# A change to a kernel

A Trainium2 kernel in raw Bass. Each change is traced through the code before it is run; then its result is given, and at the end why.

## The inputs

The reference program's inputs, by name, type and shape:

~~~text
x: float32 [128, 128, 256]
ctx_1024: float32 [128, 128, 256]
L0_attn_W_qkv: float32 [256, 768]
L0_attn_b_qkv: float32 [768]
L0_attn_W_proj: float32 [256, 256]
L0_attn_b_proj: float32 [256]
L0_xattn_Wi_w: float32 [8, 768]
L0_xattn_Wi_b: float32 [8]
L0_xattn_Wf_w: float32 [8, 768]
L0_xattn_Wf_b: float32 [8]
L0_xattn_gn_w: float32 [256]
L0_xattn_gn_b: float32 [256]
L0_ffn_W1: float32 [1024, 256]
L0_ffn_b1: float32 [1024]
L0_ffn_W2: float32 [256, 1024]
L0_ffn_b2: float32 [256]
L0_ffn_scale: float32 []
~~~

## The kernel

This version passes the check below. Parts that the changes do not touch are left out, as marked.

~~~python
from contextlib import ExitStack
import math
import numpy as np
import concourse.bass as bass
from concourse import mybir
F32 = mybir.dt.float32
BF16 = mybir.dt.bfloat16
F32R = mybir.dt.float32r
ACT = mybir.ActivationFunctionType
ALU = mybir.AluOpType
AX_X = mybir.AxisListType.X
P = 128
D = 256
S = 128
G = 4
N = G * S
KD = D // P
HID = 1024
KH = HID // P
HEADS = 8
HD = D // HEADS
R = 4
CB = 4
U = D // CB
EXTRA = CB * R
WD = D + EXTRA
EPS = 1e-5
SCALE = (D // 16) ** -0.5
TAU = math.sqrt(HD)
LN_TAU = math.log(TAU)
HI_ACT = 4
LO_POOL = 5
CLAMP = 1e12
BANDS = (-math.log(9.0), -math.log(3.0), math.log(17.0 / 3.0), math.log(19.0))
EXP_SET = "natural_log_exp_and_others"
class Counter:
    def __init__(self, handle, per, base=0):
        self.h, self.per, self.base = handle, per, base
    def at(self, it, k):
        return it * self.per + (self.base + k)
class Chain(Counter):
    def start(self, it):
        self.it, self.k = it, 0
    def link(self, eng, ins):
        self.k += 1
        ins.then_inc(self.h, 1)
        eng.wait_ge(self.h, self.at(self.it, self.k))
    def mark(self, ins):
        self.k += 1
        ins.then_inc(self.h, 1)
        return self.k
    def upto(self, *marks):
        return self.at(self.it, max(marks))
    def end(self):
        assert self.k == self.per, (self.k, self.per)
def build(nc, x, ctx_in, W_qkv, b_qkv, W_proj, b_proj, Wi_w, Wi_b, Wf_w, Wf_b, gn_w, gn_b,
          W1, b1, W2, b2, scale, out):
    NG = x.shape[0] // G
    STEPS = NG + 2
    LAST = STEPS - 1
    ctx = ExitStack()
    with ctx:
        def sb(name, shape, dt=F32):
            return ctx.enter_context(nc.sbuf_tensor(name, shape, dt))
        def sem(name):
            return ctx.enter_context(nc.semaphore(name))
        opened = []
        def per_step(name, per, base=None):
            c = Counter(sem(name), per, 1 if base is None else base)
            if base is None:
                opened.append(c)
            return c
        ident = sb("ident", [P, P])
# ... lines 74 to 84 left out
        WgT = sb("WgT", [P, 4, 32])
        gbias = sb("gbias", [P, 1])
        W1h = sb("W1h", [P, KD, HID], F32R)
        W1l = sb("W1l", [P, KD, HID], F32R)
        W2h = sb("W2h", [P, KH, WD], F32R)
        W2l = sb("W2l", [P, KH, WD], F32R)
        pick = sb("pick", [96, 32], BF16)
# ... lines 92 to 98 left out
        lntau = sb("lntau", [P, 1])
# ... lines 100 to 111 left out
        PT = sb("PT", [P, N])
        pxT = sb("pxT", [P, KD, N])
        x2 = sb("x2", [P, G, D])
        xn2 = sb("xn2", [P, G, D])
# ... lines 116 to 131 left out
        em = sb("em", [P, P])
        emT = sb("emT", [P, 32])
        dx = [qT[:, i, :] for i in range(2)]
        C = sb("C", [P, HEADS, P])
        HS = sb("HS", [P, 3 * P])
        HT = sb("HT", [P, 2, 3 * P])
# ... lines 138 to 145 left out
        Ng = sb("Ng", [P, G, D])
        x3 = xg
        xn3 = xn2
        xn3T = sb("xn3T", [P, KD, N])
        xn3h = sb("xn3h", [P, KD, N], F32R)
        xn3l = sb("xn3l", [P, KD, N], F32R)
        Z = sb("Z", [P, KD, G, 32])
        Eraw = sb("Eraw", [G * R, HID])
        Et = sb("Et", [P, HID], F32R)
        Tt = sb("Tt", [P, N], F32R)
        Ev = sb("Ev", [P, G, D])
        gs = sb("gs", [P, EXTRA])
        gsT = sb("gsT", [P, S])
        hh = sb("hh", [P, KH, N], F32R)
        hl = sb("hl", [P, KH, N], F32R)
# ... lines 161 to 169 left out
        def bank(name):
            return ctx.enter_context(nc.psum_tensor(name, [P, 512], F32))
        TAB = [bank("TA"), bank("TB")]
        UAB = [bank("UA"), bank("UB")]
        DD = bank("DD")
        QQ = bank("QQ")
        PV = bank("PV")
        GT = bank("GT")
        UP = [PV, TAB[1]] + UAB + [QQ, GT]
        w1n = [xn3T[:, :, :].rearrange("p a b -> p (a b)").rearrange("p (q d) -> p q d", q=4), vc[:, :, :]]
        w2n = [t[:, :, :].rearrange("p a b -> p (a b)") for t in (ctxT, qT)]
        stage = qpad[:, :, :, :].rearrange("p a b c -> p (a b c)")
        wn = stage[:, 0:1536].rearrange("p (k e) -> p k e", k=KD)
        wT = stage[:, 1536:3072].rearrange("p (w k d) -> p w k d", w=3, k=KD)
        wp = stage[:, 3072:3584].rearrange("p (k o) -> p k o", k=KD)
        bB = stage[:, 3584:4096].rearrange("p (w k n) -> p w k n", w=2, k=KD)
        bcol = sb("bcol", [P, 6])
        wgn = xn1T[:, 0, :].rearrange("p n -> p n")
        wg3 = xn2T[:, :, :].rearrange("p a b -> p (a b)")[0:16, 0:3 * D]
        bp_b = sc[:, 0:D]
        w1p = [t[:, 2 * j:2 * j + 2, :].rearrange("p a b -> p (a b)") for t in (Ng, ot) for j in range(2)]
        w2p = [C[:, 4 * j:4 * j + 4, :].rearrange("p a b -> p (a b)") for j in range(2)] + [pxT[:, j, :] for j in range(2)]
        s_load = sem("weights_loaded")
        s_zero = sem("zeroed")
        s_idz = sem("ident_step")
        s_set_pe = sem("setup_pe")
        s_set_v = sem("setup_dve")
        s_pre_a = sem("first_log")
        x_loaded = per_step("x_loaded", 16, 16)
        ctx_loaded = per_step("ctx_loaded", 16, 16)
        qpad_loaded = per_step("qpad_loaded", 8 * 16)
        e_loaded = per_step("e_loaded", R * 16, R * 16)
        ev_loaded = per_step("ev_loaded", R * G * 16)
        stored = per_step("stored", 16)
        xn1T_mm = per_step("xn1T_mm", 2, 2)
        ctxT_mm = per_step("ctxT_mm", 2, 2)
        xn2T_mm = per_step("xn2T_mm", 2, 2)
# ... lines 207 to 273 left out
        fill_ok = per_step("fill_ok", G)
        hl_ok = per_step("hl_ok", LO_POOL)
        ng_ok = per_step("ng_ok", G)
        v_chain = Chain(sem("dve_step"), 49)
        a_chain = Chain(sem("act_step"), 6)
        x_g = x.rearrange("(g b) s d -> g s b d", b=G)
        c_g = ctx_in.rearrange("(g b) s d -> g s b d", b=G)
        o_g = out.rearrange("(g b) s d -> g s b d", b=G)
        row = lambda a: a.rearrange("(o n) -> o n", o=1).broadcast_to([P, a.shape[0]])
        block = ctx.enter_context(nc.Block())
        @block.sync
        def _(sp):
            def load(dst, src):
                sp.dma_start(dst, src, allow_slow_non_contiguous=True).then_inc(s_load, 16)
            sp.dma_start(xin[:, :, :], x_g[0]).then_inc(x_loaded.h, 16)
            load(wn, W_qkv.rearrange("(k p) e -> p k e", p=P))
            load(wp, W_proj.rearrange("(k p) o -> p k o", p=P))
            load(bcol[:, :], b_qkv.rearrange("(n p) -> p n", p=P))
            load(bp_b, row(b_proj))
            load(wg3[0:8, :], Wi_w)
            load(wg3[8:16, :], Wf_w)
            for i in range(KD):
                load(w1n[i], W1[i * (HID // 2):(i + 1) * (HID // 2), :].rearrange("(q p) d -> p q d", p=P))
                load(w2n[i], W2[i * P:(i + 1) * P, :])
            for c in range(CB):
                load(b1c[64 * (c % 2):64 * (c % 2) + 64, c // 2:KH:2],
                     b1.rearrange("(r u c) -> u r c", r=R, c=CB)[:, :, c])
            load(gnw_b[:, :], row(gn_w))
            load(gnb_b[:, :], row(gn_b))
            load(b2_b[:, :], row(b2))
            load(sc_b[:, :], row(scale))
            sp.dma_start(ctxn[:, :, :], c_g[0]).then_inc(ctx_loaded.h, 16)
            sp.wait_ge(s_zero, 1)
            for b in range(G):
                for t, w in enumerate((Wi_b, Wf_b)):
                    load(gbias[32 * b + 8 * t:32 * b + 8 * t + 8, 0:1], w.rearrange("(n o) -> n o", o=1))
            sp.wait_ge(s_set_v, SETUP_V)
            def e_rows(it):
                sp.wait_ge(xn_ok[2].h, xn_ok[2].at(it, 1))
                sp.wait_ge(adapter_ok.h, adapter_ok.at(it, 1))
                for r in range(R):
                    sp.dma_start(Eraw[r::R, r * D:(r + 1) * D], xn3[1 + 2 * r:2 + 2 * r, :, :])\
                      .then_inc(e_loaded.h, 16)
            e_rows(-1)
            def ev_rows(it):
                sp.wait_ge(adapt_mm.h, adapt_mm.at(it, 0))
                for r in range(R):
                    for b in range(G):
                        sp.dma_start(Ev[r:R * CB:R, b, r * U:(r + 1) * U],
                                     xn3[9 + 2 * r:10 + 2 * r, b, :].rearrange("o (c u) -> o c u", c=CB))\
                          .then_inc(ev_loaded.h, 16)
            def step(it, nxt, cur, f):
                def q_rows(c):
                    for r in range(4):
                        sp.dma_start(qpad[32 * r:32 * r + 32, c, r, :], xn2T[32 * r:32 * r + 32, c, :])\
                          .then_inc(qpad_loaded.h, 16)
                sp.wait_ge(qk_mm.h, qk_mm.at(it, 0))
                sp.wait_ge(xn2T_ok.h, xn2T_ok.at(it, 0))
                q_rows(0)
                q_rows(1)
                ev_rows(it)
                sp.wait_ge(xb_ok.h, xb_ok.at(it, 1))
                sp.dma_start(xin[:, :, :], x_g[nxt]).then_inc(x_loaded.h, 16)
                sp.wait_ge(ctxT_mm.h, ctxT_mm.at(it, 0))
                sp.wait_ge(vc_ok.h, vc_ok.at(it, 1))
                sp.dma_start(ctxn[:, :, :], c_g[cur]).then_inc(ctx_loaded.h, 16)
                e_rows(it)
                sp.wait_ge(ot_ok.h, ot_ok.at(it, G))
                sp.dma_start(o_g[f], ot[:, :, :]).then_inc(stored.h, 16)
            for it in range(2):
                step(it, min(it + 1, NG - 1), it, 0)
            with sp.Fori(2, NG - 1) as it:
                step(it, it + 1, it, it - 2)
            for it in range(NG - 1, LAST):
                step(it, NG - 1, min(it, NG - 1), it - 2)
            ev_rows(LAST)
            sp.wait_ge(ot_ok.h, ot_ok.at(LAST, G))
            sp.dma_start(o_g[NG - 1], ot[:, :, :]).then_inc(stored.h, 16)
            sp.wait_ge(x_loaded.h, x_loaded.at(LAST, 0))
            sp.wait_ge(e_loaded.h, e_loaded.at(LAST, 0))
            sp.wait_ge(ctx_loaded.h, ctx_loaded.at(LAST, 0))
            sp.wait_ge(stored.h, stored.at(STEPS, 0))
        @block.gpsimd
        def _(pool):
            for c in opened:
                pool.sem_inc(c.h, 1)
            for t in (x2, xn2, x3, Z, Tt, Eraw, Et, Ev, gsT, em, W2h, W2l, WgT, gbias):
                flat = t[tuple([slice(None)] * len(t.shape))]
                last = pool.memset(flat.bitcast(F32) if t in (Et, Tt, W2h, W2l) else flat, 0.0)
            last.then_inc(s_idz, 1)
            pool.memset(ident[:, :], 0.0)
            pool.memset(sel_i[:, :], 0.0)
            pool.memset(ident_h[:, :], 0.0)
            pool.memset(later[:, :], 0.0)
            pool.memset(sel_f[:, :], 0.0)
            pool.memset(sel_nf[:, :], 0.0)
            pool.memset(pick[:, :], 0.0)
            pool.memset(onehot[:, :, :], 0.0).then_inc(s_idz, 1)
            pool.wait_ge(s_idz, 2)
            pool.affine_select(out=ident[:, :], in_=ident[:, :], compare_op=ALU.not_equal, fill=1.0,
                               base=0, pattern=[[-1, P]], channel_multiplier=1)
            for t, base, val in ((sel_i, 0, 1.0), (sel_f, -8, 1.0), (sel_nf, -8, -1.0)):
                v = t[:, :].rearrange("p (b h) -> p b h", b=G)
                pool.affine_select(out=v, in_=v, compare_op=ALU.not_equal, fill=val, base=base,
                                   pattern=[[-32, G], [-1, 8]], channel_multiplier=1)
            pool.affine_select(out=pick[0:32, :], in_=pick[0:32, :], compare_op=ALU.not_equal, fill=1.0,
                               base=0, pattern=[[-1, 32]], channel_multiplier=1)
            pool.affine_select(out=ident_h[:, :], in_=ident_h[:, :], compare_op=ALU.not_equal, fill=1.0,
                               base=0, pattern=[[-1, P]], channel_multiplier=1)
            pool.affine_select(out=later[:, :], in_=later[:, :], compare_op=ALU.is_ge, fill=-1e30,
                               base=0, pattern=[[1, P]], channel_multiplier=-1)
            pool.memset(onehot[:, 0:4, 0:1], 1.0)
            pool.memset(onehot[:, 4:8, 1:2], 1.0)
            pool.memset(ones[:, :], 1.0)
            pool.memset(lntau[:, :], LN_TAU).then_inc(s_zero, 1)
            pool.wait_ge(s_load, 16 * LOADS)
            pool.wait_ge(s_set_v, SETUP_V)
            def fill(it, b):
                if b == 0:
                    pool.wait_ge(xn3l_ok.h, xn3l_ok.at(it, 2))
                pool.wait_ge(down_mm.h, down_mm.at(it, b))
                unit = ones[:, 0:2 * R].rearrange("p (k r) -> p k r", k=2)
                for w, xt in ((W2h, xn3h), (W2l, xn3l)):
                    for c in range(CB):
                        ins = pool.tensor_tensor(w[:, 2 * c:2 * c + 2, D + R * c:D + R * c + R],
                                                 xt[:, :, b * S + 10:b * S + 10 + 2 * R:2].bitcast(F32), unit, ALU.mult)
                ins.then_inc(fill_ok.h, 1)
            def step(it, last=False):
                pool.wait_ge(x3_ok.h, x3_ok.at(it, 0))
                pool.wait_ge(stored.h, stored.at(it, 0))
                pool.tensor_tensor(ot[:, :, :], x3[:, :, :], b2_b[:, :].unsqueeze(1).broadcast_to([P, G, D]),
                                   ALU.add).then_inc(xf_ok.h, 1)
                if not last:
                    pool.wait_ge(x2_ok.h, x2_ok.at(it, 0))
                    pool.wait_ge(xn_ok[2].h, xn_ok[2].at(it, 0))
                    pool.wait_ge(xf_ok.h, xf_ok.at(it, 1))
                    pool.tensor_tensor(xg[:, :, :], x2[:, :, :], gnb_b[:, :].unsqueeze(1).broadcast_to([P, G, D]),
                                       ALU.add).then_inc(xg_ok.h, 1)
                fill(it, 0)
                for hc in range(LO_POOL):
                    pool.wait_ge(h_ok.h, h_ok.at(it, hc + 1))
                    if hc >= HI_ACT:
                        pool.wait_ge(hi_ok.h, hi_ok.at(it, hc - HI_ACT + 1))
                    pool.tensor_tensor(hl[:, hc, :], hraw[hc % 4], hh[:, hc, :].bitcast(F32), ALU.subtract)\
                        .then_inc(hl_ok.h, 1)
                if not last:
                    pool.wait_ge(x_loaded.h, x_loaded.at(it, 0))
                    pool.wait_ge(xn_ok[1].h, xn_ok[1].at(it, 0))
                    pool.wait_ge(xg_ok.h, xg_ok.at(it, 1))
                    pool.tensor_tensor(x2[:, :, :], xin[:, :, :], cvp[:, :].unsqueeze(1).broadcast_to([P, G, D]),
                                       ALU.add).then_inc(xb_ok.h, 1)
                    pool.wait_ge(hmean_ok.h, hmean_ok.at(it, 0))
                    pool.wait_ge(pv_mm.h, pv_mm.at(it, 0))
                    pool.tensor_tensor(vc[:, :, :].rearrange("p b (h d) -> p (b h) d", h=HEADS),
                                       ctxn[:, :, :].rearrange("p b (h d) -> p (b h) d", h=HEADS),
                                       hmean[:, :].unsqueeze(2).broadcast_to([P, G * HEADS, HD]),
                                       ALU.subtract).then_inc(vc_ok.h, 1)
                fill(it, 1)
                def weigh(b):
                    pool.wait_ge(HT_ok.h, HT_ok.at(it, b + 1))
                    pool.tensor_tensor(Ng[:, b, :], HT[:, b % 2, 0:D], gnw_b[:, :], ALU.mult).then_inc(ng_ok.h, 1)
                fill(it, 2)
                if not last:
                    for b in range(G):
                        weigh(b)
                fill(it, 3)
            with pool.Fori(0, LAST) as it:
                step(it)
            step(LAST, last=True)
        @block.scalar
        def _(act):
            a = a_chain
            def ln_root(i, it):
                act.wait_ge(ve_ok[i].h, ve_ok[i].at(it, 1))
                a.link(act, act.activation(lv[i][:, :], ve[i][:, :], ACT.Ln))
                act.activation(rs0[i][:, :], lv[i][:, :], ACT.Exp, scale=-0.5).then_inc(rs0_ok[i].h, 1)
# ... lines 450 to 453 left out
            act.activation(rs0[0][:, :], lv[0][:, :], ACT.Exp, scale=-0.5).then_inc(rs0_ok[0].h, 1)
            act.wait_ge(s_set_v, SETUP_V)
            def evac(it, mm, ok, banks, dst, free):
                for c in range(KD):
                    act.wait_ge(mm.h, mm.at(it, c + 1))
                    if c == 0:
                        for f in free:
                            act.wait_ge(f.h, f.at(it, f.per))
                    act.activation(dst[:, c, :], banks[c][:, :], ACT.Copy).then_inc(ok.h, 1)
            def evac_xn1T(it):
                evac(it, xn1T_mm, xn1T_ok, TAB, xn1T, [score_mm])
            def evac_xn2T(it):
                evac(it, xn2T_mm, xn2T_ok, TAB, xn2T, [gate_mm, qpad_loaded])
            def evac_ctxT(it):
                evac(it, ctxT_mm, ctxT_ok, [QQ, DD], ctxT, [qk_mm])
            def evac_qT(it, m):
                act.wait_ge(qT_mm.h, qT_mm.at(it, m + 1))
                act.wait_ge(score_mm.h, score_mm.at(it, 1))
                act.wait_ge(c_ok.h, c_ok.at(it, 2 * G))
                act.activation(qT[:, m, :], TAB[m][:, :], ACT.Identity, bias=cq[:, m:m + 1]).then_inc(qT_ok.h, 1)
# ... lines 474 to 477 left out
            evac_qT(-1, 1)
            def step(it, last=False):
                a.start(it)
                for c in range(KD):
# ... lines 482 to 505 left out
                act.wait_ge(t_ok.h, t_ok.at(it, 2))
                act.activation(Tt[96:112, :], Tt[64:80, :].bitcast(F32), ACT.Copy).then_inc(adapter_ok.h, 1)
                for hc in range(KH):
                    act.wait_ge(up_mm.h, up_mm.at(it, hc + 1))
# ... lines 510 to 517 left out
                def gsT_copy(b):
                    act.wait_ge(gsT_mm.h, gsT_mm.at(it, b + 1))
                    act.activation(gsT[0:EXTRA, :], GT[0:EXTRA, 0:S], ACT.Copy).then_inc(gsT_ok.h, 1)
                if last:
                    for b in range(G):
# ... lines 523 to 525 left out
                def dexp(b, hf):
                    act.wait_ge(d_mm.h, d_mm.at(it, 2 * b + hf + 1))
                    act.wait_ge(c_ok.h, c_ok.at(it, max(2 * b + hf - 1, 0)))
                    act.activation(dx[hf], DD[:, :], ACT.Exp)\
                        .then_inc(dexp_ok.h, 1)
                def hs(b):
                    act.wait_ge(pv_mm.h, pv_mm.at(it, b + 1))
                    act.activation(HS[:, :], PV[:, 0:3 * P], ACT.Copy).then_inc(HS_ok.h, 1)
                def ht(b):
                    act.wait_ge(ht_mm.h, ht_mm.at(it, b + 1))
                    if b == 0:
                        act.wait_ge(x3_ok.h, x3_ok.at(it, 0))
                    elif b >= 2:
                        act.wait_ge(ng_ok.h, ng_ok.at(it, b - 1))
                        act.wait_ge(hred_ok.h, hred_ok.at(it, b - 1))
                    act.activation(HT[:, b % 2, :], PV[:, 0:3 * P], ACT.Copy).then_inc(HT_ok.h, 1)
                    act.wait_ge(HT_ok.h, HT_ok.at(it, b + 1))
                    act.wait_ge(hred_ok.h, hred_ok.at(it, b))
                    act.activation(sq[:, :], HT[:, b % 2, 0:D], ACT.Square).then_inc(sq_ok.h, 1)
# ... lines 545 to 550 left out
                act.wait_ge(md_ok.h, md_ok.at(it, 1))
                act.activation(em[0:32, :], em[0:32, :], ACT.Exp, scale=-1.0, bias=lntau[0:32, :]).then_inc(em_ok.h, 1)
                dexp(0, 1)
                act.wait_ge(PT_mm.h, PT_mm.at(it, 1))
# ... lines 555 to 588 left out
            with act.Fori(0, LAST) as it:
                step(it)
            step(LAST, last=True)
        @block.vector
        def _(dve):
            v = v_chain
            setup = [0]
            def done(ins):
                setup[0] += 1
                ins.then_inc(s_set_v, 1)
                dve.wait_ge(s_set_v, setup[0])
            def ln_stats(i, X, link):
                for b in range(G):
                    ins = dve.bn_stats(stat[i][:, b, :], X[:, b, :])
                link(ins)
                ln_moments(i, link)
            def ln_moments(i, link):
                even, odd = stat[i][:, :, 0:3], stat[i][:, :, 3:6]
                dve.tensor_tensor(mean[i][:, :], even[:, :, 1], odd[:, :, 1], ALU.add)
                dve.tensor_tensor(half_gap[i][:, :], even[:, :, 1], odd[:, :, 1], ALU.subtract)
                link(dve.tensor_tensor(ve[i][:, :], even[:, :, 2], odd[:, :, 2], ALU.add))
                dve.tensor_scalar(mean[i][:, :], mean[i][:, :], 0.5, None, ALU.mult)
                dve.tensor_scalar(ve[i][:, :], ve[i][:, :], 1.0 / D, EPS, ALU.mult, ALU.add)
                link(dve.scalar_tensor_tensor(half_gap[i][:, :], half_gap[i][:, :], 0.25, half_gap[i][:, :],
                                              ALU.mult, ALU.mult))
                dve.tensor_tensor(ve[i][:, :], ve[i][:, :], half_gap[i][:, :], ALU.add).then_inc(ve_ok[i].h, 1)
            def ln_scale(i, link):
                link(dve.tensor_tensor(nt[i][:, :], rs0[i][:, :], rs0[i][:, :], ALU.mult))
                link(dve.tensor_tensor(nt[i][:, :], nt[i][:, :], ve[i][:, :], ALU.mult))
                link(dve.tensor_scalar(nt[i][:, :], nt[i][:, :], -0.5, 1.5, ALU.mult, ALU.add))
                link(dve.tensor_tensor(rs[i][:, :], nt[i][:, :], rs0[i][:, :], ALU.mult))
            def ln_apply(i, X, Xn):
                for b in range(G):
                    src, dst = X[:, b, :], Xn[:, b, :]
                    if i == 2:
                        src = src.rearrange("p (u c) -> p c u", c=CB)
                        dst = dst.rearrange("p (c u) -> p c u", c=CB)
                    ins = dve.tensor_scalar(dst, src, mean[i][:, b:b + 1], rs[i][:, b:b + 1], ALU.subtract, ALU.mult)
                ins.then_inc(xn_ok[i].h, 1)
            dve.wait_ge(x_loaded.h, 16)
            ln_stats(0, xin, done)
            dve.wait_ge(rs0_ok[0].h, 1)
            ln_scale(0, done)
            ln_apply(0, xin, xn1)
            dve.wait_ge(s_zero, 1)
            dve.wait_ge(s_load, 16 * LOADS)
            done(dve.tensor_copy(pick[32:64, :], pick[0:32, :]))
            done(dve.tensor_copy(pick[64:96, :], pick[0:32, :]))
            done(dve.tensor_copy(bB, bcol[:, 2:6].rearrange("p (w k) -> p w k", w=2).unsqueeze(3)
                                 .broadcast_to([P, 2, KD, P])))
            done(dve.tensor_tensor(wgn[0:16, 0:D], wg3[:, D:2 * D], wg3[:, 2 * D:3 * D], ALU.add))
            for i in range(4):
                done(dve.tensor_copy(
                    w1p[i].rearrange("p (q c u) -> p q c u", q=4, c=2),
                    w1n[i % 2].rearrange("p q (u c) -> p q c u", c=CB)[:, :, 2 * (i // 2):2 * (i // 2) + 2, :]))
                for o in range(KD):
                    done(dve.tensor_copy(w2p[i][:, o * D:(o + 1) * D].rearrange("p (c u) -> p c u", c=CB),
                                         w2n[o][:, i * D:(i + 1) * D].rearrange("p (u c) -> p c u", c=CB)))
            n = 0
            for w in range(3):
                n += 1
                dve.wait_ge(s_set_pe, n)
                done(dve.tensor_copy(wT[:, w, :, :].rearrange("p k d -> p (k d)"), TAB[w % 2][:, :]))
            for k in range(KD):
                n += 1
                dve.wait_ge(s_set_pe, n)
                done(dve.tensor_copy(A_w[:, k, :], UAB[k][:, 0:D]))
            for k in range(KD):
                n += 1
                dve.wait_ge(s_set_pe, n)
                done(dve.tensor_copy(Wvp[:, k, :], UAB[k][:, 0:D]))
            n += 1
            dve.wait_ge(s_set_pe, n)
            done(dve.tensor_scalar(wrow[:, :], DD[:, 0:D], SCALE, None, ALU.mult))
            done(dve.tensor_tensor(cvp[:, :], DD[:, D:2 * D], bp_b, ALU.add))
            done(dve.tensor_copy(cq[:, :], QQ[:, 0:KD]))
            done(dve.tensor_scalar(c0[:, :], QQ[:, KD:KD + 1], SCALE, None, ALU.mult))
            n += 1
            dve.wait_ge(s_set_pe, n)
            done(dve.tensor_copy(WgT[:, :, 0:16], PV[:, 0:64].rearrange("p (k n) -> p k n", k=4)))
            for i in range(4):
                n += 1
                dve.wait_ge(s_set_pe, n)
                half = slice((i % 2) * 512, (i % 2) * 512 + 512)
                src = TAB[i % 2][:, :].rearrange("p (r u c) -> p r u c", r=2, c=CB)
                hi, lo = (w[:, i // 2, half].rearrange("p (r c u) -> p r u c", r=2, c=CB) for w in (W1h, W1l))
                done(dve.tensor_copy(hi, src))
                done(dve.tensor_tensor(lo, src, hi.bitcast(F32), ALU.subtract))
            for i in range(4):
                n += 1
                dve.wait_ge(s_set_pe, n)
                src = TAB[i % 2][:, :].rearrange("p (k o) -> p k o", k=2)
                done(dve.tensor_copy(W2h[:, 2 * i:2 * i + 2, 0:D], src))
                done(dve.tensor_tensor(W2l[:, 2 * i:2 * i + 2, 0:D], src, W2h[:, 2 * i:2 * i + 2, 0:D].bitcast(F32),
                                       ALU.subtract))
            done(dve.memset(stage, 0.0))
            def value_means(it, link):
                dve.wait_ge(ctx_loaded.h, ctx_loaded.at(it, 16))
                dve.wait_ge(vc_ok.h, vc_ok.at(it, 1))
                link(dve.tensor_reduce(hmean[:, :], ctxn[:, :, :].rearrange("p b (h d) -> p (b h) d", h=HEADS),
                                       AX_X, ALU.add))
                dve.tensor_scalar(hmean[:, :], hmean[:, :], 1.0 / HD, None, ALU.mult).then_inc(hmean_ok.h, 1)
            def row_terms(it, link):
                dve.wait_ge(sc_ok.h, sc_ok.at(it, 1))
                for b in range(G):
                    product = (sc, band_a)[b // 2][:, (b % 2) * D:(b % 2) * D + D]
                    ins = dve.tensor_tensor_reduce(product, xn1[:, b, :], wrow[:, :], 1.0, 0.0, ALU.mult, ALU.add,
                                                   rowterm[:, b:b + 1])
                link(ins)
                dve.tensor_scalar(rowterm[:, :], rowterm[:, :], c0[:, 0:1], None, ALU.add).then_inc(rowterm_ok.h, 1)
            value_means(-1, done)
            row_terms(-1, done)
            assert setup[0] == SETUP_V, setup[0]
            def step(it, last=False):
                v.start(it)
                link = lambda ins: v.link(dve, ins)
                if not last:
                    dve.wait_ge(gate_mm.h, gate_mm.at(it, 1))
                    dve.tensor_scalar(gate[:, :], GT[:, 0:P], gbias[:, 0:1], None, ALU.add).then_inc(gate_ok.h, 1)
                dve.wait_ge(xn3T_ok.h, xn3T_ok.at(it, 2))
                for b in range(G):
# ... lines 710 to 717 left out
                dve.wait_ge(up_mm.h, up_mm.at(it, 0))
                dve.tensor_copy(Et[0:16, :], Eraw[:, :]).then_inc(e_ok.h, 1)
                dve.wait_ge(e_ok.h, e_ok.at(it, 1))
                dve.tensor_tensor(Et[32:48, :], Eraw[:, :], Et[0:16, :].bitcast(F32), ALU.subtract)\
                   .then_inc(e_ok.h, 1)
                if not last:
                    dve.wait_ge(lnsig_ok.h, lnsig_ok.at(it, 1))
                    link(dve.scalar_tensor_tensor(lsig[:, :], gate[:, :], 0.0, gabs[:, :], ALU.min, ALU.subtract))
# ... lines 726 to 728 left out
                for b in range(G):
                    cols = slice(b * S, (b + 1) * S)
                    ins = dve.tensor_scalar(Tt[0:16, cols], GT[32 * b:32 * b + 16, 0:S], sc_b[0:16, 0:1], None, ALU.mult)
                ins.then_inc(t_ok.h, 1)
                dve.wait_ge(t_ok.h, t_ok.at(it, 1))
                for b in range(G):
                    cols = slice(b * S, (b + 1) * S)
                    ins = dve.scalar_tensor_tensor(Tt[64:80, cols], GT[32 * b:32 * b + 16, 0:S], sc_b[0:16, 0:1],
                                                   Tt[0:16, cols].bitcast(F32), ALU.mult, ALU.subtract)
                ins.then_inc(t_ok.h, 1)
                if not last:
# ... lines 740 to 761 left out
                    neg = v.mark(dve.tensor_scalar(am[:, 1, :], am[:, 1, :], -1.0, None, ALU.mult))
                    dve.tensor_scalar(em[0:32, :], em[0:32, :], -25.0, None, ALU.max).then_inc(md_ok.h, 1)
                    dve.wait_ge(v.h, v.upto(band))
                    scores = v.mark(dve.scalar_tensor_tensor(y[:, :], band_a[:, :], 0.1, sc[:, :], ALU.max, ALU.mult))
# ... lines 766 to 772 left out
                    dve.wait_ge(v.h, v.upto(top))
                    dve.tensor_scalar(nmx[:, :], nmx[:, :], -1.0, None, ALU.mult).then_inc(y_ok.h, 1)
                    dve.wait_ge(v.h, v.upto(rest))
                    link(dve.tensor_copy(am2[:, :, :], amr[:, :, :]))
# ... lines 777 to 786 left out
                def g_out(b):
                    dve.wait_ge(down_mm.h, down_mm.at(it, b + 1))
                    dve.wait_ge(gsT_mm.h, gsT_mm.at(it, b))
                    dve.tensor_scalar(gs[:, :], UAB[b % 2][:, D:WD], sc_b[:, 0:1], None, ALU.mult)\
                        .then_inc(gs_ok.h, 1)
                def o_out(b):
                    dve.wait_ge(adapt_mm.h, adapt_mm.at(it, b + 1))
                    if b == 0:
                        dve.wait_ge(xf_ok.h, xf_ok.at(it, 1))
                    dve.tensor_tensor(ot[:, b, :], UAB[b % 2][:, 0:D], ot[:, b, :], ALU.add).then_inc(ot_ok.h, 1)
# ... lines 797 to 803 left out
                def weigh_qk(b, hf):
                    k = 2 * b + hf
                    dve.wait_ge(dexp_ok.h, dexp_ok.at(it, k + 1))
                    dve.wait_ge(qk_mm.h, qk_mm.at(it, k + 1))
                    dve.wait_ge(pv_mm.h, pv_mm.at(it, b))
                    dve.tensor_tensor(C[:, 4 * hf:4 * hf + 4, :].rearrange("p h i -> p (h i)"),
                                      dx[hf], QQ[:, :], ALU.mult)\
                        .then_inc(c_ok.h, 1)
                def head_sums(b):
                    dve.wait_ge(HT_ok.h, HT_ok.at(it, b + 1))
                    cd = cden[:, 8 * b:8 * b + 8].rearrange("p (e g) -> p e g", e=2)
                    sums = HT[:, b % 2, D:D + P].rearrange("p (g e) -> p e g", g=4)[:, 0:2, :]
                    link(dve.scalar_tensor_tensor(cd, sums, -1.0,
                                                  emT[:, 8 * b:8 * b + 8].rearrange("p (e g) -> p e g", e=2),
                                                  ALU.mult, ALU.max))
                    dve.tensor_tensor(cd, cd, sums, ALU.max)
                    dve.wait_ge(sq_ok.h, sq_ok.at(it, b + 1))
                    dve.tensor_reduce(v32[:, 8 * b:8 * b + 8], sq[:, :].rearrange("p (h d) -> p h d", h=HEADS),
                                      AX_X, ALU.add).then_inc(hred_ok.h, 1)
# ... lines 823 to 882 left out
                dve.wait_ge(v.h, v.upto(normed))
                dve.tensor_tensor(x3[:, :, :], Ng[:, :, :], xg[:, :, :], ALU.add).then_inc(x3_ok.h, 1)
                dve.wait_ge(x3_ok.h, x3_ok.at(it, 1))
                for b in range(G):
                    ins = dve.bn_stats(stat[2][:, b, :], x3[:, b, :])
                link(ins)
                g_out(3)
# ... lines 890 to 892 left out
                dve.wait_ge(xn2T_mm.h, xn2T_mm.at(it, 2))
                ln_apply(2, x3, xn3)
                o_out(2)
                o_out(3)
                v.end()
            with dve.Fori(0, LAST) as it:
                step(it)
            step(LAST, last=True)
        @block.tensor
        def _(pe):
            def transposes(it, src, banks, mm, waits, chunks=range(KD)):
                for w, k in waits:
                    pe.wait_ge(w.h, w.at(it, k))
                for c in chunks:
                    for b in range(G):
                        ins = pe.transpose(banks[c][:, b * S:(b + 1) * S], src[:, b, c * P:(c + 1) * P], ident[:, :])
                    ins.then_inc(mm.h, 1)
            def turn_xn1(it):
                transposes(it, xn1, TAB, xn1T_mm, [(xn_ok[0], 1), (x2_ok, G)])
            def turn_xn2(it, c):
                transposes(it, xn2, TAB, xn2T_mm, [(xn_ok[1], 1), (xn1T_ok, 2)], [c])
            def turn_ctx(it):
                transposes(it, ctxn, [QQ, DD], ctxT_mm, [(ctx_loaded, 16), (dexp_ok, 2 * G), (c_ok, 2 * G)])
            def project_q(it, m, k):
                pe.wait_ge(xn2T_ok.h, xn2T_ok.at(it, m + 1))
                ins = pe.matmul(TAB[m][:, :], A_w[:, k, m * P:(m + 1) * P], xn1T[:, k, :],
                                start=(k == 0), stop=(k == 1))
                if k == 1:
                    ins.then_inc(qT_mm.h, 1)
            pe.wait_ge(s_zero, 1)
            pe.wait_ge(s_load, 16 * LOADS)
            for w in range(3):
                if w == 2:
                    pe.wait_ge(s_set_v, V_WT)
                for ec in range(KD):
                    for kd in range(KD):
                        ins = pe.transpose(TAB[w % 2][:, ec * D + kd * P:ec * D + kd * P + P],
                                           wn[:, kd, w * D + ec * P:w * D + ec * P + P], ident[:, :])
                ins.then_inc(s_set_pe, 1)
            pe.wait_ge(s_set_v, V_WT + 2)
            for k in range(KD):
                for ec in range(KD):
                    ins = pe.matmul(UAB[k][:, 0:D], wT[:, 0, ec, k * P:(k + 1) * P], wT[:, 1, ec, :],
                                    start=(ec == 0), stop=(ec == 1))
                ins.then_inc(s_set_pe, 1)
            for k in range(KD):
                pe.wait_ge(s_set_v, V_WT + 3 + k)
                for ec in range(KD):
                    ins = pe.matmul(UAB[k][:, 0:D], wT[:, 2, ec, k * P:(k + 1) * P], wp[:, ec, :],
                                    start=(ec == 0), stop=(ec == 1))
                ins.then_inc(s_set_pe, 1)
            for ec in range(KD):
                pe.matmul(DD[:, 0:D], bB[:, 0, ec, :], wT[:, 0, ec, :], start=(ec == 0), stop=(ec == 1))
            for ec in range(KD):
                pe.matmul(DD[:, D:2 * D], bB[:, 1, ec, :], wp[:, ec, :], start=(ec == 0), stop=(ec == 1))
            for m in range(KD):
                for ec in range(KD):
                    pe.matmul(QQ[:, m:m + 1], wT[:, 1, ec, m * P:(m + 1) * P], bcol[:, ec:ec + 1],
                              start=(ec == 0), stop=(ec == 1))
            for ec in range(KD):
                ins = pe.matmul(QQ[:, KD:KD + 1], bB[:, 0, ec, :], bcol[:, ec:ec + 1], start=(ec == 0), stop=(ec == 1))
            ins.then_inc(s_set_pe, 1)
            for k in range(4):
                src = wg3[0:16, k * P:(k + 1) * P] if k < 2 else wgn[0:16, (k - 2) * P:(k - 1) * P]
                ins = pe.transpose(PV[:, 16 * k:16 * k + 16], src, ident[0:16, 0:16])
            ins.then_inc(s_set_pe, 1)
            for i in range(4):
                pe.wait_ge(s_set_v, V_TAB + 2 * i)
                for q in range(4):
                    src = w1p[i][:, q * P:(q + 1) * P]
                    ins = pe.transpose(TAB[i % 2][:, q * P:(q + 1) * P], src, ident[:, :])
                ins.then_inc(s_set_pe, 1)
            for i in range(4):
                pe.wait_ge(s_set_v, V_TAB + 8 + 2 * i)
                for kk in range(2):
                    for oc in range(KD):
                        src = w2p[i][:, oc * D + kk * P:oc * D + kk * P + P]
                        ins = pe.transpose(TAB[i % 2][:, kk * D + oc * P:kk * D + oc * P + P], src, ident[:, :])
                ins.then_inc(s_set_pe, 1)
            pe.wait_ge(s_set_v, SETUP_V)
            turn_xn1(-1)
            turn_xn2(-1, 0)
            turn_xn2(-1, 1)
            turn_ctx(-1)
            for m in range(KD):
                for k in range(KD):
                    project_q(-1, m, k)
            def step(it, last=False):
                pe.wait_ge(gsT_ok.h, gsT_ok.at(it, 0))
                pe.wait_ge(xn2T_ok.h, xn2T_ok.at(it, 0))
                pe.wait_ge(ctxT_ok.h, ctxT_ok.at(it, 0))
                if not last:
                    for k in range(4):
                        src = xn2T if k < 2 else ctxT
                        for b in range(G):
                            ins = pe.matmul(GT[32 * b:32 * b + 32, 0:S], WgT[:, k, :], src[:, k % 2, b * S:(b + 1) * S],
                                            start=(k == 0), stop=(k == 3))
                    ins.then_inc(gate_mm.h, 1)
                transposes(it, xn3, [QQ, DD], xn3T_mm, [(xn_ok[2], 0)])
                pe.wait_ge(qT_ok.h, qT_ok.at(it, 0))
                if not last:
                    for b in range(G):
                        for k in range(KD):
                            ins = pe.matmul(TAB[0][:, b * S:(b + 1) * S], qT[:, k, b * S:(b + 1) * S],
                                            xn1T[:, k, b * S:(b + 1) * S], start=(k == 0), stop=(k == 1))
                    ins.then_inc(score_mm.h, 1)
                if not last:
                    pe.wait_ge(gate_ok.h, gate_ok.at(it, 1))
                pe.wait_ge(z_ok.h, z_ok.at(it, 1))
# ... lines 1002 to 1022 left out
                def up_adapter(hc):
                    if hc == 0:
                        pe.wait_ge(adapter_ok.h, adapter_ok.at(it, 1))
                    pe.matmul(UP[hc % 6][:, :], Et[:, hc * P:(hc + 1) * P], Tt[:, :], start=False, stop=True)\
                      .then_inc(up_mm.h, 1)
                for hc in range(3):
                    up(hc)
                if not last:
                    pe.wait_ge(csum_ok.h, csum_ok.at(it, 1))
                    pe.matmul(DD[0:32, 0:P], sel_i[:, :], gate[:, :], start=True, stop=False)
                    pe.matmul(DD[0:32, 0:P], sel_nf[:, :], csum[:, :], start=False, stop=True)
                    pe.matmul(DD[0:32, P:2 * P], sel_f[:, :], csum[:, :], start=True, stop=True).then_inc(sel_mm.h, 1)
                up(3)
                up(4)
# ... lines 1037 to 1060 left out
                def turn_g(b, w, k):
                    pe.wait_ge(w.h, w.at(it, k))
                    pe.wait_ge(gs_ok.h, gs_ok.at(it, b + 1))
                    pe.transpose(GT[0:EXTRA, 0:S], gs[:, :], ident[:, :]).then_inc(gsT_mm.h, 1)
                def adapt(b):
                    pe.wait_ge(gsT_ok.h, gsT_ok.at(it, b + 1))
                    if b == 0:
                        pe.wait_ge(ev_loaded.h, ev_loaded.at(it, R * G * 16))
                    pe.matmul(UAB[b % 2][:, 0:D], gsT[:, :], Ev[:, b, :], start=False, stop=True,
                              skip_group_check=True).then_inc(adapt_mm.h, 1)
                if last:
                    down(0)
# ... lines 1073 to 1096 left out
                def qk(b, hf):
                    pe.wait_ge(c_ok.h, c_ok.at(it, 2 * b + hf))
                    if b == 0 and hf == 0:
                        pe.wait_ge(qpad_loaded.h, qpad_loaded.at(it, 8 * 16))
                    pe.matmul(QQ[:, :], ctxT[:, hf, b * S:(b + 1) * S], qpad[:, hf, :, b * S:(b + 1) * S],
                              start=True, stop=True).then_inc(qk_mm.h, 1)
                def pv(b):
                    pe.wait_ge(HT_ok.h, HT_ok.at(it, b))
# ... lines 1105 to 1116 left out
                def turn_h(b):
                    pe.wait_ge(HS_ok.h, HS_ok.at(it, b + 1))
                    for k in range(3):
                        ins = pe.transpose(PV[:, k * P:(k + 1) * P], HS[:, k * P:(k + 1) * P], ident[:, :])
                    ins.then_inc(ht_mm.h, 1)
# ... lines 1122 to 1134 left out
                for m in range(KD):
                    for b in range(G):
                        ins = pe.matmul(TAB[m][:, b * S:(b + 1) * S], xn1[:, b, m * P:(m + 1) * P],
                                        PT[:, b * S:(b + 1) * S], start=True, stop=True)
                    ins.then_inc(px_mm.h, 1)
                pe.wait_ge(em_ok.h, em_ok.at(it, 1))
                pe.wait_ge(gsT_ok.h, gsT_ok.at(it, 1))
                pe.transpose(GT[:, 0:P], em[:, :], ident[:, :]).then_inc(em_mm.h, 1)
                adapt(0)
                decay(1, 0)
# ... lines 1145 to 1178 left out
                project_q(it, 0, 0)
                project_q(it, 0, 1)
                turn_g(2, gsT_ok, 2)
                down(3)
                adapt(2)
                project_q(it, 1, 0)
                turn_g(3, gsT_ok, 3)
                project_q(it, 1, 1)
                adapt(3)
            with pe.Fori(0, LAST) as it:
                step(it)
            step(LAST, last=True)
LOADS = 6 + 2 * KD + CB + 4 + 2 * G
SETUP_V = 7 + 4 + 12 + 3 + 2 + 2 + 4 + 1 + 8 + 8 + 1 + 2
V_WT = 7 + 4 + 12 + 1
V_TAB = 7 + 4 + 12 + 3 + 2 + 2 + 4 + 1
def kernel(**inputs):
    import concourse.bacc as bacc
    from concourse.bass_utils import run_bass_kernel_spmd
    nc = bacc.Bacc("TRN2", target_bir_lowering=False, num_devices=1)
    names = ["x", "ctx_1024", "L0_attn_W_qkv", "L0_attn_b_qkv", "L0_attn_W_proj", "L0_attn_b_proj",
             "L0_xattn_Wi_w", "L0_xattn_Wi_b", "L0_xattn_Wf_w", "L0_xattn_Wf_b", "L0_xattn_gn_w",
             "L0_xattn_gn_b", "L0_ffn_W1", "L0_ffn_b1", "L0_ffn_W2", "L0_ffn_b2", "L0_ffn_scale"]
    arrays, args = {}, []
    for name in names:
        a = np.ascontiguousarray(inputs[name])
        if a.ndim == 0:
            a = a.reshape(1)
        arrays[name] = a
        args.append(nc.dram_tensor(name, a.shape, mybir.dt.from_np(a.dtype), kind="ExternalInput").ap())
    out = nc.dram_tensor("out", arrays["x"].shape, F32, kind="ExternalOutput").ap()
    build(nc, *args, out)
    r = run_bass_kernel_spmd(nc, [arrays], core_ids=[0])
    return r.results[0]["out"]
~~~

## The check

Each version is built for the chip and then run in the instruction-level simulator with its race detector on. The run must end, and the outputs must be finite and agree with the reference within bounds. A version can fail by a data race, a semaphore race, a deadlock, NaN or inf, wrong values, a read of memory that it has not written, or a refusal by the build. The simulator fills memory that was never written with NaN and refuses most reads of bytes that still belong to an earlier tile.

## Change 1, to the kernel above

~~~diff
--- before.py
+++ after.py
@@ -189,8 +189,11 @@
         bp_b = sc[:, 0:D]
         w1p = [t[:, 2 * j:2 * j + 2, :].rearrange("p a b -> p (a b)") for t in (Ng, ot) for j in range(2)]
         w2p = [C[:, 4 * j:4 * j + 4, :].rearrange("p a b -> p (a b)") for j in range(2)] + [pxT[:, j, :] for j in range(2)]
-        s_load = sem("weights_loaded")
+        s_load_a = sem("attention_weights_loaded")
+        s_load = sem("other_weights_loaded")
+        s_ident = sem("ident_made")
         s_zero = sem("zeroed")
+        s_qpad = sem("qpad_zeroed")
         s_idz = sem("ident_step")
         s_set_pe = sem("setup_pe")
         s_set_v = sem("setup_dve")
@@ -283,15 +286,15 @@
         block = ctx.enter_context(nc.Block())
         @block.sync
         def _(sp):
-            def load(dst, src):
-                sp.dma_start(dst, src, allow_slow_non_contiguous=True).then_inc(s_load, 16)
+            def load(dst, src, signal=s_load):
+                sp.dma_start(dst, src, allow_slow_non_contiguous=True).then_inc(signal, 16)
             sp.dma_start(xin[:, :, :], x_g[0]).then_inc(x_loaded.h, 16)
-            load(wn, W_qkv.rearrange("(k p) e -> p k e", p=P))
-            load(wp, W_proj.rearrange("(k p) o -> p k o", p=P))
-            load(bcol[:, :], b_qkv.rearrange("(n p) -> p n", p=P))
-            load(bp_b, row(b_proj))
-            load(wg3[0:8, :], Wi_w)
-            load(wg3[8:16, :], Wf_w)
+            load(wn, W_qkv.rearrange("(k p) e -> p k e", p=P), s_load_a)
+            load(wp, W_proj.rearrange("(k p) o -> p k o", p=P), s_load_a)
+            load(bcol[:, :], b_qkv.rearrange("(n p) -> p n", p=P), s_load_a)
+            load(bp_b, row(b_proj), s_load_a)
+            load(wg3[0:8, :], Wi_w, s_load_a)
+            load(wg3[8:16, :], Wf_w, s_load_a)
             for i in range(KD):
                 load(w1n[i], W1[i * (HID // 2):(i + 1) * (HID // 2), :].rearrange("(q p) d -> p q d", p=P))
                 load(w2n[i], W2[i * P:(i + 1) * P, :])
@@ -307,7 +310,7 @@
             for b in range(G):
                 for t, w in enumerate((Wi_b, Wf_b)):
                     load(gbias[32 * b + 8 * t:32 * b + 8 * t + 8, 0:1], w.rearrange("(n o) -> n o", o=1))
-            sp.wait_ge(s_set_v, SETUP_V)
+            sp.wait_ge(s_qpad, 1)
             def e_rows(it):
                 sp.wait_ge(xn_ok[2].h, xn_ok[2].at(it, 1))
                 sp.wait_ge(adapter_ok.h, adapter_ok.at(it, 1))
@@ -357,11 +360,7 @@
         def _(pool):
             for c in opened:
                 pool.sem_inc(c.h, 1)
-            for t in (x2, xn2, x3, Z, Tt, Eraw, Et, Ev, gsT, em, W2h, W2l, WgT, gbias):
-                flat = t[tuple([slice(None)] * len(t.shape))]
-                last = pool.memset(flat.bitcast(F32) if t in (Et, Tt, W2h, W2l) else flat, 0.0)
-            last.then_inc(s_idz, 1)
-            pool.memset(ident[:, :], 0.0)
+            pool.memset(ident[:, :], 0.0).then_inc(s_idz, 1)
             pool.memset(sel_i[:, :], 0.0)
             pool.memset(ident_h[:, :], 0.0)
             pool.memset(later[:, :], 0.0)
@@ -371,7 +370,7 @@
             pool.memset(onehot[:, :, :], 0.0).then_inc(s_idz, 1)
             pool.wait_ge(s_idz, 2)
             pool.affine_select(out=ident[:, :], in_=ident[:, :], compare_op=ALU.not_equal, fill=1.0,
-                               base=0, pattern=[[-1, P]], channel_multiplier=1)
+                               base=0, pattern=[[-1, P]], channel_multiplier=1).then_inc(s_ident, 1)
             for t, base, val in ((sel_i, 0, 1.0), (sel_f, -8, 1.0), (sel_nf, -8, -1.0)):
                 v = t[:, :].rearrange("p (b h) -> p b h", b=G)
                 pool.affine_select(out=v, in_=v, compare_op=ALU.not_equal, fill=val, base=base,
@@ -385,8 +384,15 @@
             pool.memset(onehot[:, 0:4, 0:1], 1.0)
             pool.memset(onehot[:, 4:8, 1:2], 1.0)
             pool.memset(ones[:, :], 1.0)
-            pool.memset(lntau[:, :], LN_TAU).then_inc(s_zero, 1)
+            pool.memset(lntau[:, :], LN_TAU)
+            for t in (WgT, x2, xn2, x3, Z, Eraw, Ev, gsT, em):
+                pool.memset(t[tuple([slice(None)] * len(t.shape))], 0.0)
+            for t in (Tt, Et):
+                pool.memset(t[:, :].bitcast(F32), 0.0)
+            pool.memset(gbias[:, :], 0.0).then_inc(s_zero, 1)
             pool.wait_ge(s_load, 16 * LOADS)
+            pool.wait_ge(s_set_v, V_BIAS)
+            pool.memset(stage, 0.0).then_inc(s_qpad, 1)
             pool.wait_ge(s_set_v, SETUP_V)
             def fill(it, b):
                 if b == 0:
@@ -630,20 +636,10 @@
             dve.wait_ge(rs0_ok[0].h, 1)
             ln_scale(0, done)
             ln_apply(0, xin, xn1)
-            dve.wait_ge(s_zero, 1)
-            dve.wait_ge(s_load, 16 * LOADS)
-            done(dve.tensor_copy(pick[32:64, :], pick[0:32, :]))
-            done(dve.tensor_copy(pick[64:96, :], pick[0:32, :]))
+            dve.wait_ge(s_load_a, 16 * LOADS_A)
             done(dve.tensor_copy(bB, bcol[:, 2:6].rearrange("p (w k) -> p w k", w=2).unsqueeze(3)
                                  .broadcast_to([P, 2, KD, P])))
             done(dve.tensor_tensor(wgn[0:16, 0:D], wg3[:, D:2 * D], wg3[:, 2 * D:3 * D], ALU.add))
-            for i in range(4):
-                done(dve.tensor_copy(
-                    w1p[i].rearrange("p (q c u) -> p q c u", q=4, c=2),
-                    w1n[i % 2].rearrange("p q (u c) -> p q c u", c=CB)[:, :, 2 * (i // 2):2 * (i // 2) + 2, :]))
-                for o in range(KD):
-                    done(dve.tensor_copy(w2p[i][:, o * D:(o + 1) * D].rearrange("p (c u) -> p c u", c=CB),
-                                         w2n[o][:, i * D:(i + 1) * D].rearrange("p (u c) -> p c u", c=CB)))
             n = 0
             for w in range(3):
                 n += 1
@@ -663,9 +659,23 @@
             done(dve.tensor_tensor(cvp[:, :], DD[:, D:2 * D], bp_b, ALU.add))
             done(dve.tensor_copy(cq[:, :], QQ[:, 0:KD]))
             done(dve.tensor_scalar(c0[:, :], QQ[:, KD:KD + 1], SCALE, None, ALU.mult))
+            dve.wait_ge(s_load, 16 * LOADS_B)
+            for i in range(4):
+                done(dve.tensor_copy(
+                    w1p[i].rearrange("p (q c u) -> p q c u", q=4, c=2),
+                    w1n[i % 2].rearrange("p q (u c) -> p q c u", c=CB)[:, :, 2 * (i // 2):2 * (i // 2) + 2, :]))
+            for i in range(4):
+                for o in range(KD):
+                    done(dve.tensor_copy(w2p[i][:, o * D:(o + 1) * D].rearrange("p (c u) -> p c u", c=CB),
+                                         w2n[o][:, i * D:(i + 1) * D].rearrange("p (u c) -> p c u", c=CB)))
             n += 1
             dve.wait_ge(s_set_pe, n)
+            dve.wait_ge(s_zero, 1)
             done(dve.tensor_copy(WgT[:, :, 0:16], PV[:, 0:64].rearrange("p (k n) -> p k n", k=4)))
+            done(dve.tensor_copy(pick[32:64, :], pick[0:32, :]))
+            done(dve.tensor_copy(pick[64:96, :], pick[0:32, :]))
+            done(dve.memset(W2h[:, :, D:WD].bitcast(F32), 0.0))
+            done(dve.memset(W2l[:, :, D:WD].bitcast(F32), 0.0))
             for i in range(4):
                 n += 1
                 dve.wait_ge(s_set_pe, n)
@@ -681,7 +691,6 @@
                 done(dve.tensor_copy(W2h[:, 2 * i:2 * i + 2, 0:D], src))
                 done(dve.tensor_tensor(W2l[:, 2 * i:2 * i + 2, 0:D], src, W2h[:, 2 * i:2 * i + 2, 0:D].bitcast(F32),
                                        ALU.subtract))
-            done(dve.memset(stage, 0.0))
             def value_means(it, link):
                 dve.wait_ge(ctx_loaded.h, ctx_loaded.at(it, 16))
                 dve.wait_ge(vc_ok.h, vc_ok.at(it, 1))
@@ -919,8 +928,8 @@
                                 start=(k == 0), stop=(k == 1))
                 if k == 1:
                     ins.then_inc(qT_mm.h, 1)
-            pe.wait_ge(s_zero, 1)
-            pe.wait_ge(s_load, 16 * LOADS)
+            pe.wait_ge(s_ident, 1)
+            pe.wait_ge(s_load_a, 16 * LOADS_A)
             for w in range(3):
                 if w == 2:
                     pe.wait_ge(s_set_v, V_WT)
@@ -957,13 +966,13 @@
                 ins = pe.transpose(PV[:, 16 * k:16 * k + 16], src, ident[0:16, 0:16])
             ins.then_inc(s_set_pe, 1)
             for i in range(4):
-                pe.wait_ge(s_set_v, V_TAB + 2 * i)
+                pe.wait_ge(s_set_v, V_W1 if i < 2 else V_TAB + 2 * (i - 1))
                 for q in range(4):
                     src = w1p[i][:, q * P:(q + 1) * P]
                     ins = pe.transpose(TAB[i % 2][:, q * P:(q + 1) * P], src, ident[:, :])
                 ins.then_inc(s_set_pe, 1)
             for i in range(4):
-                pe.wait_ge(s_set_v, V_TAB + 8 + 2 * i)
+                pe.wait_ge(s_set_v, V_TAB + 8 + 2 * (i - 1))
                 for kk in range(2):
                     for oc in range(KD):
                         src = w2p[i][:, oc * D + kk * P:oc * D + kk * P + P]
@@ -1188,10 +1197,14 @@
             with pe.Fori(0, LAST) as it:
                 step(it)
             step(LAST, last=True)
-LOADS = 6 + 2 * KD + CB + 4 + 2 * G
-SETUP_V = 7 + 4 + 12 + 3 + 2 + 2 + 4 + 1 + 8 + 8 + 1 + 2
-V_WT = 7 + 4 + 12 + 1
-V_TAB = 7 + 4 + 12 + 3 + 2 + 2 + 4 + 1
+LOADS_A = 6
+LOADS = 2 * KD + CB + 4 + 2 * G
+LOADS_B = LOADS - 2 * G
+V_WT = 7 + 2 + 1
+V_BIAS = V_WT + 2 + 2 + 2 + 4
+V_W1 = V_BIAS + 4
+V_TAB = V_W1 + 8 + 1 + 2 + 2
+SETUP_V = V_TAB + 8 + 8 + 2
 def kernel(**inputs):
     import concourse.bacc as bacc
     from concourse.bass_utils import run_bass_kernel_spmd
~~~

### Trace

1. Hunks in order.
   - Semaphores: `s_load` splits into `s_load_a` (six attention loads) and `s_load` (the rest). `s_ident` and `s_qpad` are new.
   - sync: `load` takes a signal, and the wait before `e_rows(-1)` moves from `s_set_v` to `s_qpad`.
   - gpsimd: the `ident` memset alone gives the first `s_idz`. `s_ident` sits on the `ident` select. The large memsets move later and end with `gbias` and `s_zero`. W2h and W2l leave the list. The `stage` memset moves here behind `V_BIAS`.
   - vector: the first wait becomes `16 * LOADS_A`. The w1p/w2p copies move behind `16 * LOADS_B`. The pick copies and WgT follow `s_zero`. Two memsets of `W2h/W2l[:, :, D:WD]` are added, and the `stage` memset goes.
   - tensor: the first waits become `s_ident` and `s_load_a`. The W1/W2 thresholds move.
   - Constants are recomputed.

2. Do the `s_set_v` counts agree?
   - `ln_stats` gives 3 and `ln_scale` reaches 7. bB is 8 and wgn is 9.
   - The wT copies are 10, 11, 12. `V_WT` = 10, so TAB[0] is evacuated before w == 2 reuses it.
   - A_w is 13, 14 and Wvp is 15, 16. wrow, cvp, cq, c0 are 17 to 20, and `V_BIAS` = 20.
   - w1p is 21 to 24 and `V_W1` = 24. w2p is 25 to 32, WgT is 33, the picks are 34, 35, the two memsets are 36, 37, and `V_TAB` = 37.
   - W1 is 38 to 45, W2 is 46 to 53, and the last two links reach 55 = `SETUP_V`.
   The assert holds.

3. Are the PE thresholds right for TAB reuse? W1 i = 2 waits 37 + 2 = 39, the hi and lo copies out of TAB[0] for i = 0. i = 3 waits 41. W2 i = 0 waits 37 + 8 − 2 = 43, the lo copy of W1 i = 2; i = 1 waits 45, i = 2 waits 47, and i = 3 waits 49. Each matches the pair that frees its bank. For W1 i = 0 and 1, TAB[0] and TAB[1] were emptied by done 12. w2p is ready at 32. Closed.

4. Can setup deadlock? Pool reaches `s_zero` without waiting for loads or DVE, and SP then issues the bias loads. PE reaches its ninth `s_set_pe` needing only dones up to 16. DVE takes n = 9 after its w1p/w2p copies, and PE's next wait of 24 lies before that. Pool needs s_load 320 and done 20; SP needs `s_qpad`. No cycle appears.

5. Is the Pool memset of `stage` early? wn, wT, wp and bB live in it, and their last PE reader is the QQ matmul carrying the eighth `s_set_pe`. DVE waits for that before dones 17 to 20. PE matmuls complete in order, so done 20 covers every PE read. The target is SBUF, so GpSimd may write it. The q_rows DMAs come after `sp.wait_ge(s_qpad, 1)`. Closed.

6. Are the moved memsets safe against aliases? x2, xn2, xg, Z, Eraw, Ev, gsT, em, Tt and Et are none of the staging tensors (xn3T, vc, ctxT, qT, qpad, Ng, ot, C, pxT, xn1T, xn2T, sc). The WgT copy is behind `s_zero`. `e_rows(-1)` reads xn2 after `s_qpad`, which Pool signals after its zeros. W2h and W2l columns 0:256 are written by the four W2 copies, two kk each, and 256:272 by the memsets, so every column has a writer.

7. Does the first `s_load_a` wait name its loads? Exactly six loads increment it, and the wait is 96, the full total. Only the full sum meets it.

8. Does `dve.wait_ge(s_load, 16 * LOADS_B)` name its loads? LOADS = 4 + 4 + 4 + 8 = 20 and LOADS_B = 12, so the wait is 192 out of a total of 320. The intended twelve are w1n, w2n, b1c, gnw_b, gnb_b, b2_b and sc_b. The other eight, the gbias loads, use the default `signal=s_load` as well.

9. Are those eight held back until the twelve land? SP waits only `sp.wait_ge(s_zero, 1)` before them. `s_zero` comes from `pool.memset(gbias[:, :], 0.0)`, and the Pool instructions before it wait only on `s_idz` and on no load. SP never waits on `s_load` either. So all twenty can be in flight together. Issue order on SP does not settle it: the Trainium skill's DMA page states that completion is not FIFO per issuing engine, and that two in-flight DMAs sharing a semaphore can let a threshold pass before the earlier one has landed.

10. By hand: if ten of the twelve have finished, `s_load` is 160. Two finished gbias loads make 192, and DVE passes with, for example, w2n[1] still landing. HWDGE also writes 16 − k at once: a gbias load has an 8-partition destination, so at most 8 engines post and at least 8 of its 16 counts arrive before any data. The increments meeting 192 are therefore not determined. The w1n and w2n copies then read bytes that nothing orders. Before the change every such wait was for the full total, which only all loads could meet.

11. Who now orders gbias before its reader? DVE reads `gbias[:, 0:1]` in step 0 after `gate_mm.at(0, 1)`. PE's route to that is SETUP_V plus the evacuations. The only printed wait that covers all twenty loads is Pool's `pool.wait_ge(s_load, 16 * LOADS)`, and DVE's setup waits nothing that Pool signals after it. The printed lines thus also leave the gbias DMA writes unordered with the gate add. The ACT setup lines are partly left out, so a wait there cannot be excluded. This is a second fault, a data race met later in program order than the 192 wait.

12. Does `s_ident` cover its use? PE setup needs only ident, and the signal sits on the select that completes it. The sel, pick and onehot fills are covered through `s_zero`, which DVE waits before WgT, and so through SETUP_V. Closed.

13. Weighing: counts, banks and zeroing hold. The first fault is the wait for 192 on a semaphore that eight unordered DMAs also raise. It is a property of the ordering, not of one lucky schedule. The gbias race comes after it. The forecast is a semaphore race, with a data race as the next possible report.

Verdict before the run: it fails with a semaphore race (chance of passing: 6 in 100).

### Result

The version failed with a semaphore race.

~~~text
SemaphoreRace: DVE (I-1035) waits for semaphore $101 other_weights_loaded >= 192, which can be met by SP (I-59) (incremented it to 16), SP (I-60) (incremented it to 32), SP (I-61) (incremented it to 48), SP (I-62) (incremented it to 64), SP (I-63) (incremented it to 80), SP (I-64) (incremented it to 96), SP (I-65) (incremented it to 112), SP (I-66) (incremented it to 128), SP (I-67) (incremented it to 144), SP (I-68) (incremented it to 160), SP (I-69) (incremented it to 176), SP (I-70) (incremented it to 192) and also by SP (I-67) (incremented it to 144), SP (I-68) (incremented it to 160), SP (I-69) (incremented it to 176), SP (I-70) (incremented it to 192), SP (I-73) (incremented it to 208), SP (I-74) (incremented it to 224), SP (I-75) (incremented it to 240), SP (I-76) (incremented it to 256), SP (I-77) (incremented it to 272), SP (I-78) (incremented it to 288), SP (I-79) (incremented 
~~~

## Trying a fix

Steps 8 to 10 found this: I-59 to I-70 are the twelve intended loads, and I-73 onwards, before the message is cut, are `gbias` loads raising the same semaphore past 192. A semaphore of their own, waited for in full by DVE, also closes step 11's unordered `gbias` read.

~~~diff
--- before.py
+++ after.py
@@ -192,4 +192,5 @@
         s_load_a = sem("attention_weights_loaded")
         s_load = sem("other_weights_loaded")
+        s_bias = sem("gate_bias_loaded")
         s_ident = sem("ident_made")
         s_zero = sem("zeroed")
@@ -310,5 +311,5 @@
             for b in range(G):
                 for t, w in enumerate((Wi_b, Wf_b)):
-                    load(gbias[32 * b + 8 * t:32 * b + 8 * t + 8, 0:1], w.rearrange("(n o) -> n o", o=1))
+                    load(gbias[32 * b + 8 * t:32 * b + 8 * t + 8, 0:1], w.rearrange("(n o) -> n o", o=1), s_bias)
             sp.wait_ge(s_qpad, 1)
             def e_rows(it):
@@ -660,5 +661,5 @@
             done(dve.tensor_copy(cq[:, :], QQ[:, 0:KD]))
             done(dve.tensor_scalar(c0[:, :], QQ[:, KD:KD + 1], SCALE, None, ALU.mult))
-            dve.wait_ge(s_load, 16 * LOADS_B)
+            dve.wait_ge(s_load, 16 * LOADS)
             for i in range(4):
                 done(dve.tensor_copy(
@@ -672,4 +673,5 @@
             dve.wait_ge(s_set_pe, n)
             dve.wait_ge(s_zero, 1)
+            dve.wait_ge(s_bias, 16 * 2 * G)
             done(dve.tensor_copy(WgT[:, :, 0:16], PV[:, 0:64].rearrange("p (k n) -> p k n", k=4)))
             done(dve.tensor_copy(pick[32:64, :], pick[0:32, :]))
@@ -1199,6 +1201,5 @@
             step(LAST, last=True)
 LOADS_A = 6
-LOADS = 2 * KD + CB + 4 + 2 * G
-LOADS_B = LOADS - 2 * G
+LOADS = 2 * KD + CB + 4
 V_WT = 7 + 2 + 1
 V_BIAS = V_WT + 2 + 2 + 2 + 4
~~~

With `LOADS` at 12, the DVE and Pool waits for 192 name the full total of their semaphore. The eight bias loads reach 128 on their own one, and DVE waits for that before `WgT`, hence before the gate add. SP issues them after `s_zero`, which Pool raises without waiting for DVE, so no cycle arises. The `s_set_v` counts do not move. The remaining risk is a left-out wait or a hidden second race; a pass is likely. Chance of passing: 85 in 100.

The patched version passed the check.

The pass confirms that the 192 wait, now its semaphore's full total, is settled, and that no second race stops the run; it was not run on a chip. The patch cures the fault and keeps the split. DVE holds `WgT` and the rest of its setup for the biases, though the gate add is their only printed reader. That bias wait was not tested apart, so the race of step 11 stays unproven.

## Why change 1 failed

A wait for part of a load semaphore's total is sound only if each increment outside the awaited set is ordered after the wait, or after the increments that the wait counted. The eight `gbias` increments are ordered after neither. In the kernel before the change DVE and PE waited for `16 * LOADS`, the whole total, which also covered `gbias`.

On a chip the result can be wrong: DVE could copy `w1n` or `w2n` bytes that have not landed. Not run on a chip.

The trace in hindsight. The forecast was right, and steps 8 to 10 decided it; the run bears them out. Step 4's "dones up to 16" is loose: PE's waits before its ninth `s_set_pe` reach only `V_WT + 3 + k` = 14, so the finding of no cycle stands.

Step 11's second fault was not reported. It rests on printed waits, while some ACT setup lines are left out, so it stays likely. The patched version does not have it: `dve.wait_ge(s_bias, 16 * 2 * G)` stands in DVE's setup. Step 10's statement about early counts of an 8-partition load follows the DMA page and was not measured here.

To carry over. When a load semaphore is split or a wait lowered to part of its total, list every DMA that increments it and check that those outside the awaited set are ordered after the wait or after the increments it counts.
